# A change to a kernel

A Trainium2 kernel in raw Bass. Each change is traced through the code before it is run; then its result is given, and at the end why.

## The inputs

The reference program's inputs, by name, type and shape:

~~~text
L0_attn_hidden_states: float32 [2, 2048, 1024]
L0_attn_w_qkv: float32 [1536, 1024]
L0_attn_b_qkv: float32 [1536]
L0_attn_w_dense: float32 [1024, 1024]
L0_attn_b_dense: float32 [1024]
L0_ffn_W: float32 [1024, 1024]
L0_ffn_b: float32 [1024]
L0_ffn_A: float32 [1024, 32]
L0_ffn_Bmat: float32 [32, 1024]
L0_ffn_LiMEs: float32 [8, 32]
~~~

## The kernel

This version passes the check below. Parts that the changes do not touch are left out, as marked.

~~~python
from contextlib import ExitStack
import concourse.bass as bass
from concourse import mybir
ALU = mybir.AluOpType
ACT = mybir.ActivationFunctionType
F32 = mybir.dt.float32
F16 = mybir.dt.float16
BF16 = mybir.dt.bfloat16
AX = mybir.AxisListType
RMAX = bass.bass_isa.ReduceOp.max
P = 128
B, S, D = 2, 2048, 1024
KC = D // P
N_KV, QH, HD = 8, 4, 32
HALF = HD // 2
GROUPS = B * N_KV
TG = 512
STEPS = B * S // TG
E, RANK = 8, 32
NQK = N_KV * (QH + 1) * HD
NF = NQK // P
NV = N_KV * HD
NAT = E + RANK
W1N = NQK + NV + NAT
BLK, LOCAL, VERT = 64, 16, 8
NT = S // P
NCH = S // TG
SM_SCALE = 1.0 / HD
ALPHA_OVER_RANK = 16.0 / RANK
WS = 256.0
CS = 256.0
SHIFT = 2048.0
NEG = -1.0e30
LOWEST = -3.0e38
LN_EPS = 1e-5
SCALE_EPS = 1e-6
ONES_ROW = 256.0
PSUM_BANK = 512
STACK = 3 * HD
ZROWS = 3 * RANK + 3
VALUES_AT, SUMS_AT, SUMS_LAG = 1, 3, 1
def is_vertical(block):
    return (block + 1) % VERT == 0
def max_banks(t):
    banks = []
    if 2 * t + 1 < LOCAL:
        start, n = 0, P * (t + 1)
    else:
        start, n = BLK * (2 * t - LOCAL + 2), P * (LOCAL // 2)
    full, rest = n // PSUM_BANK, n % PSUM_BANK
    for seg in range(full):
        for h in range(QH):
            banks.append(dict(t=t, heads=[h], pieces=[(start + seg * PSUM_BANK, PSUM_BANK)], seg=seg,
                              mask="diagonal" if rest == 0 and seg == full - 1 else None))
    if rest:
        per = min(QH, PSUM_BANK // rest)
        for h in range(0, QH, per):
            banks.append(dict(t=t, heads=list(range(h, h + per)), pieces=[(start + full * PSUM_BANK, rest)],
                              seg=full, mask="diagonal"))
    if start > 0:
        oldest = 2 * t - LOCAL + 1
        pieces = [(BLK * oldest, BLK)]
        pieces += [(BLK * j, BLK) for j in range(oldest) if is_vertical(j)]
        banks.append(dict(t=t, heads=list(range(QH)), pieces=pieces, seg=full,
                          mask=None if is_vertical(oldest) else "late queries"))
    return banks
def key_units(c):
    per = TG // BLK
    units = []
    for j in range(min(NT, (c + 1) * TG // P)):
        lo, hi = max(per * c, 2 * j), min(per * c + per - 1, 2 * j + LOCAL)
        if is_vertical(2 * j + 1):
            hi = per * c + per - 1
        if lo > hi:
            continue
        far = max(0, hi - max(lo, 2 * j + LOCAL) + 1)
        units.append((j, lo, hi - lo + 1, 2 * j >= per * c, far))
    return sorted(units, key=lambda u: (-(u[2] == per), u[1], u[2] if u[1] == per * c else -u[2]))
def sum_groups(c):
    units = key_units(c)
    spans = [((lo - c * (TG // BLK)) * BLK, n * BLK) for _, lo, n, _, _ in units]
    groups, i = [], 0
    while i < len(units):
        a, wa = spans[i]
        if i + 1 < len(units):
            b, wb = spans[i + 1]
            start, end = max(a, b), min(a + wa, b + wb)
            if end - start >= 2 * BLK:
                direct = []
                for j, (x, w) in ((i, spans[i]), (i + 1, spans[i + 1])):
                    if x < start:
                        direct.append((j, x, start - x))
                    if x + w > end:
                        direct.append((j, end, x + w - end))
                groups.append(((i, i + 1), (start, end - start), direct))
                i += 2
                continue
        groups.append(((i,), None, [(i, a, wa)]))
        i += 1
    return groups
def max_stream():
    out, due = [], []
    for c in range(NCH):
        for t in range(c * NCH, c * NCH + TG // P):
            for bank in max_banks(t):
                out.append(("bank", bank))
                due = [(n - 1, d) for n, d in due]
                while due and due[0][0] == 0:
                    out.append(("row", due.pop(0)[1]))
        out.append(("fold", c))
        due.append((3, c))
    out += [("row", d) for _, d in due]
    return out
def bank_columns(bank):
    return len(bank["heads"]) * sum(w for _, w in bank["pieces"])
def attention_order():
    maxima = max_stream()
    units = [(c, i, u) for c in range(NCH) for i, u in enumerate(key_units(c))]
    total = sum(bank_columns(m[1]) for m in maxima if m[0] == "bank")
    done, row_at = 0, {}
    for kind, m in maxima:
        if kind == "bank":
            done += bank_columns(m)
        elif kind == "row":
            row_at[m] = done
    begin, at = {}, 0
    span = sum(QH * BLK * u[2] for _, _, u in units)
    for c, i, u in units:
        if i == 0:
            begin[c] = at * total / span
        at += QH * BLK * u[2]
    lead = max(row_at[c] - begin[c] for c in range(NCH)) + 10000
    ahead, done = 0, 0
    while done < lead:
        if maxima[ahead][0] == "bank":
            done += bank_columns(maxima[ahead][1])
        ahead += 1
    stream = [(0, m) for m in maxima[ahead:]] + [(1, m) for m in maxima] + [(2, m) for m in maxima[:ahead]]
    order, pos, taken, at = [], 0, 0, 0
    pending, sums_due = [], []
    for s in range(2):
        for c, i, u in units:
            for h in range(QH):
                if h == VALUES_AT and pending:
                    order += values_of(pending[0], sums_due)
                if h == SUMS_AT and pending:
                    pending.pop(0)
                    order += sums_of(sums_due, SUMS_LAG)
                order.append(("scores", s, c, i, u, h))
                at += BLK * u[2]
                while pos < len(stream) and taken < at * total / span:
                    g, (kind, m) = stream[pos]
                    order.append((kind, g, m))
                    if kind == "bank":
                        taken += bank_columns(m)
                    pos += 1
            pending.append((s, c, i, u))
    while pos < len(stream):
        g, (kind, m) = stream[pos]
        order.append((kind, g, m))
        pos += 1
    order += values_of(pending.pop(0), sums_due) + sums_of(sums_due, 0)
    return with_inversions(order), maxima[:ahead]
def with_inversions(order):
    out, due = [], []
    for o in order:
        out.append(o)
        if o[0] == "bank" and due:
            out.append(due.pop(0))
        elif o[0] == "totals":
            due += [("invert", o[1], o[2], piece) for piece in range(TG // P)] + [("split", o[1], o[2])]
    return out + due
def values_of(unit, sums_due):
    s, c, i, u = unit
    last = i == len(key_units(c)) - 1
    groups = sum_groups(c)
    for n, group in enumerate(groups):
        if group[0][-1] == i:
            sums_due.append([s, c, n, group, n == len(groups) - 1, -1])
    return [("values", s, c, i, u, last)] + ([("context", s, c)] if last else [])
def sums_of(sums_due, lag):
    out = []
    for due in sums_due:
        due[-1] += 1
    while sums_due and sums_due[0][-1] >= lag:
        s, c, n, group, last, _ = sums_due.pop(0)
        out.append(("sums", s, c, n, group, last))
        if last:
            out.append(("totals", s, c))
    return out
def mk_recurrent_d1(nc, x, w1, b_qk, b_v, w_out, b_out, b_ffn, adapter_out, limes, limes_t, rope, consts, out):
    q_parts = nc.dram_tensor("q_parts", [2, GROUPS + 1, P, S], F16).ap()
    k_parts = nc.dram_tensor("k_parts", [2, GROUPS + 1, HD, S], F16).ap()
    xt_parts = nc.dram_tensor("xt_parts", [2, STEPS, P, KC * TG], F16).ap()
    ctx_parts = nc.dram_tensor("ctx_parts", [2, GROUPS, NCH, P, TG], F16).ap()
    v_parts = nc.dram_tensor("v_parts", [GROUPS + 1, P, NT * HD], F32).ap()
    with ExitStack() as whole:
        def keep(name, shape, dt):
            return whole.enter_context(nc.sbuf_tensor(name, shape, dt))
        ident32 = keep("ident32", [P, P], F32)
        ident16 = keep("ident16", [P, P], F16)
        ident_bf = keep("ident_bf", [P, P], BF16)
        pair_odd = keep("pair_odd", [P, P], F32)
        mask_q = keep("mask_q", [P, P], BF16)
        mask_k = keep("mask_k", [P, P], BF16)
        mask_early = keep("mask_early", [P, BLK], BF16)
        mask_late = keep("mask_late", [P, BLK], BF16)
        zstack = keep("zstack", [P, B * S], F16)
        bstack = keep("bstack", [P, D], F16)
        banks = [whole.enter_context(nc.psum_tensor(f"bank{i}", [P, PSUM_BANK], F32)) for i in range(8)]
        with ExitStack() as stage:
            natural = stage.enter_context(nc.sbuf_tensor("natural", [P, B * NT, NAT], F32))
            project(nc, x, w1, b_qk, b_v, rope, consts, q_parts, k_parts, xt_parts, ident32, ident16,
                    ident_bf, pair_odd, mask_q, mask_k, mask_early, mask_late, v_parts, natural, banks)
            route(nc, limes, limes_t, adapter_out, b_ffn, natural, ident32, pair_odd, zstack, bstack, banks)
        with ExitStack() as stage:
            w_hi = stage.enter_context(nc.sbuf_tensor("w_hi", [P, 2 * KC, D], F16))
            w_lo = stage.enter_context(nc.sbuf_tensor("w_lo", [P, 2 * KC, D], F16))
            attend(nc, q_parts, k_parts, v_parts, ctx_parts, w_out, w_hi, w_lo, ident16, ident_bf,
                   mask_q, mask_k, mask_early, mask_late, banks)
            finish(nc, x, xt_parts, ctx_parts, w_hi, w_lo, zstack, bstack, b_out, out, banks)
def project(nc, x, w1, b_qk, b_v, rope, consts, q_parts, k_parts, xt_parts, ident32, ident16,
            ident_bf, pair_odd, mask_q, mask_k, mask_early, mask_late, v_parts, natural, banks):
    WP = P
    pieces = [(c, min(WP, W1N - c)) for c in range(0, W1N, WP)]
    TT = TG // P
    STAGES = 3
    with ExitStack() as ctx:
        def sb(name, shape, dt):
            return ctx.enter_context(nc.sbuf_tensor(name, shape, dt))
        def sem(name):
            return ctx.enter_context(nc.semaphore(name))
# ... lines 233 to 255 left out
        TURN, PROJ = banks[0:2], banks[2:6]
# ... lines 257 to 289 left out
        PADS = 5 * 16
        def wait_xt(eng, r, s):
            eng.wait_ge(xt_lo_done, LO0 + r * 2 * KC + (s + 1) * KC)
        TURN_AT = 2
# ... lines 294 to 314 left out
                    def store_xt(s):
                        sp.wait_ge(xt_lo_done, LO0 + r * 2 * KC + (s + 1) * KC)
                        for part, xt in enumerate((xt_hi, xt_lo)):
                            sp.dma_start(xt_parts[part, r * 2 + s],
                                         xt[s][:, :, :].rearrange("p k t -> p (k t)")).then_inc(xt_stored[s], 16)
# ... lines 320 to 343 left out
        @block.gpsimd
        def _(pool):
            nc.gpsimd.memset(zero16[:, :, :], 0.0)
            nc.gpsimd.memset(zero32[:, :, :], 0.0).then_inc(zeroed, 1)
            pool.sem_inc(rotated_done, RING0)
            with pool.Fori(0, B) as b:
                with pool.Fori(0, 2) as rr:
                    r = b * 2 + rr
                    for s in range(2):
                        for f in range(NF):
                            k = r * 2 * NF + s * NF + f
                            pool.wait_ge(parts_done, RING0 + k + 1)
                            pool.wait_ge(r_lo_done, k + 1)
                            nc.gpsimd.tensor_tensor(rotated[f % 2][:, :], by_cos[f % 2][:, :], by_sin[f % 2][:, :],
                                                    ALU.add).then_inc(rotated_done, 1)
# ... lines 359 to 374 left out
                    def deviate(s):
                        act.wait_ge(moments_done, r * 2 * TT + (s + 1) * TT)
                        nc.scalar.activation(deviation[:, :], moments[:, :, 1], ACT.Sqrt,
                                             bias=eps[:, 0:1]).then_inc(deviation_done, 1)
                    def split_xt(s, k):
                        if k == 0:
                            act.wait_ge(projected, r * 2 * (NF + TT) + (s + 1) * (NF + TT))
                            act.wait_ge(xt_stored[s], STORED0 + 32 * r)
                        act.wait_ge(turned, TURNED0 + r * 2 * KC + s * KC + k + 1)
                        nc.scalar.activation(xt_hi[s][:, k, :], TURN[k % 2][:, :], ACT.Copy).then_inc(xt_hi_done, 1)
                    def split_rotated(s, f):
                        act.wait_ge(rotated_done, RING0 + r * 2 * NF + s * NF + f + 1)
                        act.wait_ge(r_stored[f % 2], 64 + r * 64 * NF + s * 64 * (NF // 2) + 64 * (f // 2))
                        nc.scalar.activation(r_hi[f % 2][:, :], rotated[f % 2][:, :], ACT.Copy).then_inc(r_hi_done, 1)
                    def load_x(s):
                        act.wait_ge(turned, r * 2 * KC + (s + 1) * KC)
                        for t in range(TT):
                            act.dma_start(xin[:, t, :], x_v[r * 2 + s, t]).then_inc(x_loaded[t], 16)
# ... lines 393 to 412 left out
        def _(dve):
# ... lines 414 to 419 left out
            for dst, at, w in ((ident32, 0, P), (ident16, 0, P), (ident_bf, 0, P), (pair_odd, P, P),
                               (mask_q, 2 * P, P), (mask_k, 3 * P, P), (mask_early, 4 * P, BLK),
                               (mask_late, 4 * P + BLK, BLK)):
                nc.vector.tensor_copy(dst[:, :], cpack[:, at:at + w]).then_inc(c_ready, 1)
            for n, (c, w) in enumerate(pieces):
                dve.wait_ge(w_hi_done, n + 1)
# ... lines 426 to 450 left out
                    def split_xt(s, k):
                        dve.wait_ge(xt_hi_done, r * 2 * KC + s * KC + k + 1)
                        nc.vector.tensor_tensor(xt_lo[s][:, k, :], TURN[k % 2][:, :], xt_hi[s][:, k, :],
                                                ALU.subtract).then_inc(xt_lo_done, 1)
                    def split_rotated(s, f):
                        dve.wait_ge(r_hi_done, r * 2 * NF + s * NF + f + 1)
                        nc.vector.tensor_tensor(r_lo[f % 2][:, :], rotated[f % 2][:, :], r_hi[f % 2][:, :],
                                                ALU.subtract).then_inc(r_lo_done, 1)
# ... lines 459 to 494 left out
        def _(pe):
            pe.sem_inc(turned, TURNED0)
            pe.sem_inc(projected, PROJ0)
            pe.wait_ge(c_ready, 8)
            pe.wait_ge(w_lo_done, len(pieces))
            with pe.Fori(0, B) as b:
                with pe.Fori(0, 2) as rr:
                    r = b * 2 + rr
                    def turn(s, k):
                        if k == 0:
                            pe.wait_ge(xn_done, r * 2 * TT + (s + 1) * TT)
                        pe.wait_ge(xt_lo_done, r * 2 * KC + s * KC + k + 1)
                        for t in range(TT):
                            last = nc.tensor.transpose(TURN[k % 2][:, t * P:(t + 1) * P],
                                                       xin[:, t, k * P:(k + 1) * P], ident32[:, :])
                        last.then_inc(turned, 1)
                    for k in range(KC):
                        turn(0, k)
                    for s in range(2):
                        wait_xt(pe, r, s)
                        for i in range(NF + TT):
# ... lines 516 to 522 left out
                            for k in range(KC):
# ... lines 524 to 533 left out
                                for m, (stay, move) in enumerate(pairs):
                                    last = nc.tensor.matmul(dst, stay, move, start=(k == 0 and m == 0),
                                                            stop=(k == KC - 1 and m == 2))
                            last.then_inc(projected, 1)
def route(nc, limes, limes_t, adapter_out, b_ffn, natural, ident32, pair_odd, zstack, bstack, banks):
    NTOK = B * NT
    with ExitStack() as ctx:
        def sb(name, shape, dt):
            return ctx.enter_context(nc.sbuf_tensor(name, shape, dt))
        def sem(name):
            return ctx.enter_context(nc.semaphore(name))
# ... lines 545 to 577 left out
        def _(sp):
            sp.dma_start(lim[:, :], limes).then_inc(loaded, 16)
            sp.dma_start(lim_t[:, :], limes_t).then_inc(loaded, 16)
            sp.dma_start(amat[:, :], adapter_out).then_inc(loaded, 16)
            sp.dma_start(brow[:, :], b_ffn).then_inc(loaded, 16)
            sp.wait_ge(b_steps, 5)
            for i in range(3):
                sp.dma_start(bstack[3 * RANK + i:3 * RANK + i + 1, :], bparts[0:1, i, :]).then_inc(b_placed, 16)
            sp.wait_ge(b_placed, 48)
        @block.tensor
        def _(pe):
            pe.wait_ge(loaded, 64)
            for i in range(STEPS):
                for t in range(TG // P):
                    last = nc.tensor.matmul(banks[i][0:RANK, t * P:(t + 1) * P], natural[:, i * 4 + t, E:NAT],
                                            ident32[:, :], start=(t == 0), stop=(t == 3))
                last.then_inc(pe_step, 1)
            pe.wait_ge(act_step, STEPS)
            for t in range(NTOK):
                last = nc.tensor.matmul(banks[0][:, t * E:(t + 1) * E], z_t[:, t // 4, (t % 4) * P:(t % 4 + 1) * P],
                                        lim_t[:, :], start=(t == 0), stop=(t == NTOK - 1))
            last.then_inc(pe_step, 1)
            pe.wait_ge(dve_step, 2)
            nc.tensor.matmul(banks[1][:, :], pair_odd[:, :], both[:, :, :].rearrange("p a n -> p (a n)"),
                             start=True, stop=True).then_inc(pe_step, 1)
            pe.wait_ge(mixed, 1)
            for i in range(STEPS):
                for t in range(TG // P):
                    last = nc.tensor.matmul(banks[i][0:E, t * P:(t + 1) * P], weights[:, i * 4 + t, :],
                                            ident32[:, :], start=(t == 0), stop=(t == 3))
                last.then_inc(pe_step, 1)
            for i in range(STEPS):
                pe.wait_ge(act_step, STEPS + 3 + i)
# ... lines 611 to 613 left out
        def _(act):
            for i in range(STEPS):
                act.wait_ge(pe_step, i + 1)
                nc.scalar.activation(z_t[:, i, :], banks[i][0:RANK, :], ACT.Copy).then_inc(act_step, 1)
            act.wait_ge(reduced, 1)
            nc.scalar.activation(work[:, :, :], work[:, :, :], ACT.Exp).then_inc(act_step, 1)
            act.wait_ge(reduced, 2)
            nc.scalar.activation(logits[:, :, :], equal[:, :, :], ACT.Exp, scale=-2.0).then_inc(act_step, 1)
            for i in range(STEPS):
                act.wait_ge(pe_step, STEPS + 2 + i + 1)
                nc.scalar.activation(w_t[:, i, :], banks[i][0:E, :], ACT.Copy).then_inc(act_step, 1)
        @block.gpsimd
        def _(pool):
            pool.wait_ge(dve_step, 3)
            nc.gpsimd.partition_all_reduce(top_all[:, :], tops[:, :], P, RMAX).then_inc(zstacked, 1)
        @block.vector
        def _(dve):
            count = [0]
            def step(ins):
                count[0] += 1
                ins.then_inc(b_steps, 1)
                dve.wait_ge(b_steps, count[0])
            def wide(t):
                return t[:, :].unsqueeze(2).to_broadcast([P, NTOK, E])
# ... lines 638 to 671 left out
            step(nc.vector.scalar_tensor_tensor(work[:, :, :].rearrange("p t e -> p (t e)"),
                                                equal[:, :, :].rearrange("p t e -> p (t e)"), -2.0,
                                                probs[:, :, :].rearrange("p t e -> p (t e)"), ALU.mult, ALU.add))
            step(nc.vector.tensor_reduce(m2[:, :], work[:, :, :], AX.X, ALU.max))
            step(nc.vector.tensor_scalar(ties[:, :], ties[:, :], 2.0, None, ALU.is_ge))
            step(nc.vector.tensor_tensor(ties[:, :], ties[:, :], m1[:, :], ALU.mult))
            step(nc.vector.tensor_tensor(m2[:, :], m2[:, :], ties[:, :], ALU.max))
            nc.vector.tensor_tensor(equal[:, :, :], probs[:, :, :], wide(m2), ALU.subtract).then_inc(reduced, 1)
            dve.wait_ge(act_step, STEPS + 2)
            step(nc.vector.tensor_scalar(logits[:, :, :], logits[:, :, :], 1.0, None, ALU.add))
            step(nc.vector.reciprocal(logits[:, :, :], logits[:, :, :]))
            step(nc.vector.tensor_tensor(work[:, :, :], probs[:, :, :], logits[:, :, :], ALU.mult))
            step(nc.vector.tensor_reduce(m1[:, :], work[:, :, :], AX.X, ALU.add))
            step(nc.vector.tensor_scalar(m1[:, :], m1[:, :], 1e-9, None, ALU.add))
            step(nc.vector.reciprocal(m1[:, :], m1[:, :]))
            nc.vector.tensor_tensor(weights[:, :, :], work[:, :, :], wide(m1), ALU.mult).then_inc(mixed, 1)
            for i in range(STEPS):
                dve.wait_ge(pe_step, 2 * STEPS + 2 + i + 1)
                toks = slice(i * TG, (i + 1) * TG)
                step(nc.vector.scalar_tensor_tensor(zp[:, i % 2, :], banks[i][0:RANK, :], ALPHA_OVER_RANK,
                                                    z_t[:, i, :], ALU.mult, ALU.mult))
                step(nc.vector.tensor_copy(zstack[0:RANK, toks], zp[:, i % 2, :]))
                nc.vector.tensor_copy(zstack[2 * RANK:3 * RANK, toks], zp[:, i % 2, :])
                nc.vector.tensor_tensor(zstack[RANK:2 * RANK, toks], zp[:, i % 2, :], zstack[0:RANK, toks], ALU.subtract)
            nc.vector.tensor_copy(m1[:, :], m2[:, :]).then_inc(mixed, 1)
            dve.wait_ge(mixed, 2)
def attend(nc, q_parts, k_parts, v_parts, ctx_parts, w_out, w_hi, w_lo, ident16, ident_bf,
           mask_q, mask_k, mask_early, mask_late, banks):
    order, lead = attention_order()
    UNITS = len([1 for o in order if o[0] == "values"])
    BANKS = len([1 for o in order if o[0] in ("bank", "row")])
    LEAD_BANKS = len([1 for k, _ in lead if k in ("bank", "row")])
    LEAD_ROWS = len([1 for k, _ in lead if k == "row"])
    LEAD_FOLDS = len([1 for k, _ in lead if k == "fold"])
    MAXRING, SCORERING, PROBRING, ADDRING = 3, 3, 5, 2
    SUMS = [o for o in order if o[0] == "sums"]
    ADDS = [o for o in SUMS if o[4][1] is not None]
    STEPS2 = GROUPS // 2
    with ExitStack() as ctx:
        def sb(name, shape, dt):
            return ctx.enter_context(nc.sbuf_tensor(name, shape, dt))
        def sem(name):
            return ctx.enter_context(nc.semaphore(name))
        q_stack = [sb(f"q_stack{i}", [STACK + 1, QH, S], F16) for i in range(2)]
        k_stack = [sb(f"k_stack{i}", [STACK + 1, S], F16) for i in range(2)]
        v_slot = [sb(f"v_slot{i}", [P, NT, HD], F32) for i in range(2)]
        ones = sb("ones", [P, HD], F32)
        partial = [sb(f"partial{i}", [P, NCH, 3, QH * (TG // P)], F32) for i in range(2)]
        top = [sb(f"top{i}", [P, NCH, QH * (TG // P)], F32) for i in range(2)]
        shift = [sb(f"shift{i}", [P, NCH, QH * (TG // P)], F16) for i in range(2)]
        shift_row = [sb(f"shift_row{i}", [QH * (TG // P), P], F16) for i in range(2)]
        probs = [sb(f"probs{i}", [P, QH, TG], F32) for i in range(PROBRING)]
        pair = [sb(f"pair{i}", [P, QH, TG], F32) for i in range(ADDRING)]
        total = [sb(f"total{i}", [P, TG], F32) for i in range(2)]
        context = [sb(f"context{i}", [P, TG], F32) for i in range(2)]
        scaled = sb("scaled", [P, TG], F32)
        c_hi = [sb(f"c_hi{i}", [P, TG], F16) for i in range(2)]
        c_lo = [sb(f"c_lo{i}", [P, TG], F16) for i in range(2)]
        wst = sb("wst", [P, D], F32)
        MAXB, SCOREB, CTXB, SUMB = banks[0:3], banks[3:6], banks[6], banks[7]
        qk_loaded = [sem(f"qk_loaded{i}") for i in range(2)]
        set_up = sem("set_up")
# ... lines 734 to 738 left out
        score_full = sem("score_full")
        prob_done = sem("prob_done")
# ... lines 741 to 752 left out
        TILES = TG // P
        MAX0 = MAXRING
        PROB0 = SCORERING
        VAL0 = PROBRING
        CTX0 = 2
        PLACED = 16 * QH
        ROW0 = PLACED
        ONE0 = 1
        def group_of(r, g):
            return r * 2 + g
        def load_group(eng, slot, n):
            q = q_stack[slot]
            k = k_stack[slot]
            for row, part in enumerate((0, 1, 0)):
                for a in range(2):
                    at = row * HD + a * HALF
                    eng.dma_start(q[at:at + HALF, :, :],
                                  q_parts[part, n, a * QH * HALF:(a + 1) * QH * HALF, :].rearrange("(h r) t -> r h t", r=HALF)
                                  ).then_inc(qk_loaded[slot], 16)
            for row, part in enumerate((0, 0, 1)):
                eng.dma_start(k[row * HD:(row + 1) * HD, :], k_parts[part, n]).then_inc(qk_loaded[slot], 16)
            eng.dma_start(v_slot[slot][:, :, :].rearrange("p t d -> p (t d)"), v_parts[n]).then_inc(qk_loaded[slot], 16)
        LOADS = 10 * 16
        def unit_end(s, c):
            return sum(len(key_units(i)) for i in range(NCH)) * s + sum(len(key_units(i)) for i in range(c + 1))
        def prob_slot(unit):
            return unit % PROBRING
        def first_unit(s, c):
            return unit_end(s, c) - len(key_units(c))
        def sums_before(s, c):
            return len([1 for o in SUMS if (o[1], o[2]) < (s, c)])
        def freed_by(unit):
            adds = sums = 0
            before = unit - PROBRING
            a = 0
            for n, (_, s, c, _, (members, added, direct), _) in enumerate(SUMS):
                a += added is not None
                if before >= 0 and before in [first_unit(s, c) + m for m in members]:
                    if added is not None:
                        adds = a
                    if before in [first_unit(s, c) + m for m, _, _ in direct]:
                        sums = n + 1
            return adds, sums
        block = ctx.enter_context(nc.Block())
        @block.sync
        def _(sp):
            w_v = w_out.rearrange("(m p) d -> m p d", p=P)
            def load_weights(r, i):
                sp.wait_ge(wst_lo, ONE0 + 2 * r + i)
                sp.dma_start(wst[:, :], w_v[r * 2 + i]).then_inc(wst_loaded, 16)
            def store(r, s, c):
                k = (s * NCH + c) % 2
                sp.wait_ge(c_lo_done, CTX0 + r * 2 * NCH + s * NCH + c + 1)
                for part, half in enumerate((c_hi, c_lo)):
                    sp.dma_start(ctx_parts[part, group_of(r, s), c], half[k][:, :]).then_inc(c_stored[k], 16)
            def place_row(r, k, n, c, slot):
                sp.wait_ge(max_read, MAX0 + r * BANKS + k + 1)
                for h in range(QH):
                    sp.dma_start(q_stack[slot][STACK:STACK + 1, h, c * TG:(c + 1) * TG],
                                 shift_row[n % 2][h * TILES:(h + 1) * TILES, :]).then_inc(row_placed[n % 2], 16)
# ... lines 813 to 819 left out
            with sp.Fori(0, STEPS2) as r:
                sp.wait_ge(values_done, VAL0 + r * UNITS)
                load_group(sp, 1, r * 2 + 1)
                load_weights(r, 0)
                k, n = LEAD_BANKS, LEAD_ROWS
                for o in order:
# ... lines 826 to 834 left out
                    if o[0] == "context":
# ... lines 836 to 838 left out
                        if (s, c) == (0, NCH - 1):
                            sp.wait_ge(values_done, VAL0 + r * UNITS + UNITS // 2)
                            load_group(sp, 0, r * 2 + 2)
                store(r, 1, NCH - 1)
# ... lines 843 to 847 left out
        @block.gpsimd
        def _(pool):
            for i in range(2):
                nc.gpsimd.memset(k_stack[i][STACK:STACK + 1, :], SHIFT).then_inc(set_up, 1)
# ... lines 852 to 854 left out
            pool.sem_inc(c_stored[1], 32)
            def split(r, s, c):
                k = (s * NCH + c) % 2
                n = r * 2 * NCH + s * NCH + c + 1
                pool.wait_ge(context_out, CTX0 + n)
                pool.wait_ge(c_stored[k], 32 + r * 32 * NCH + 32 * ((s * NCH + c) // 2))
                pool.wait_ge(c_lo_done, CTX0 + n - 1)
                pool.wait_ge(inverted, r * 2 * NCH * TILES + (s * NCH + c + 1) * TILES)
                nc.gpsimd.tensor_tensor(c_hi[k][:, :], context[k][:, :], total[k][:, :], ALU.mult)
                nc.gpsimd.tensor_tensor(scaled[:, :], context[k][:, :], total[k][:, :], ALU.mult).then_inc(scaled_done, 1)
                pool.wait_ge(scaled_done, n)
                nc.gpsimd.tensor_tensor(c_lo[k][:, :], scaled[:, :], c_hi[k][:, :],
                                        ALU.subtract).then_inc(c_lo_done, 1)
            def add(r, a):
                _, s, c, n, (members, (start, width), _), _ = ADDS[a]
                at = [(key_units(c)[m][1] - c * (TG // BLK)) * BLK for m in members]
                units = [first_unit(s, c) + m for m in members]
                pool.wait_ge(prob_done, PROB0 + r * QH * UNITS + (units[1] + 1) * QH)
                pool.wait_ge(summed, ONE0 + r * len(SUMS) + (SUMS.index(ADDS[a - ADDRING]) + 1 if a >= ADDRING else 0))
                first, second = (probs[prob_slot(u)][:, :, start - x:start - x + width] for u, x in zip(units, at))
                nc.gpsimd.tensor_tensor(pair[a % ADDRING][:, :, 0:width], first, second, ALU.add).then_inc(pair_added, 1)
            with pool.Fori(0, STEPS2) as r:
                a = unit = 0
# ... lines 878 to 888 left out
        def _(act):
# ... lines 890 to 892 left out
            with act.Fori(0, STEPS2) as r:
                k = 0
                unit = -1
                for o in order:
                    if o[0] == "scores":
                        _, s, c, i, (j, lo, n, diagonal, far), h = o
                        if h == 0:
                            unit += 1
                            act.wait_ge(values_done, r * UNITS + max(unit + 1, VAL0))
                            adds, sums = freed_by(unit)
                            if adds or unit < PROBRING:
                                act.wait_ge(pair_added, ONE0 + r * len(ADDS) + adds)
                            if sums or unit < PROBRING:
                                act.wait_ge(summed, ONE0 + r * len(SUMS) + sums)
                        act.wait_ge(score_full, r * QH * UNITS + k + 1)
                        nc.scalar.activation(probs[prob_slot(unit)][:, h, 0:BLK * n], SCOREB[k % SCORERING][:, 0:BLK * n],
                                             ACT.Exp, scale=SM_SCALE).then_inc(prob_done, 1)
                        k += 1
                    elif o[0] == "context":
                        _, s, c = o
                        q = s * NCH + c
                        act.wait_ge(values_done, VAL0 + r * UNITS + unit_end(s, c))
                        act.wait_ge(c_lo_done, r * 2 * NCH + q + 1)
                        nc.scalar.activation(context[q % 2][:, :], CTXB[:, :], ACT.Copy).then_inc(context_out, 1)
                        if q in (1, 5):
                            i = q // 4
# ... lines 919 to 921 left out
                    elif o[0] == "totals":
                        _, s, c = o
                        q = s * NCH + c
                        act.wait_ge(summed, ONE0 + r * len(SUMS) + sums_before(s, c) + len(sum_groups(c)))
                        act.wait_ge(c_lo_done, r * 2 * NCH + q + 1)
                        nc.scalar.activation(total[q % 2][:, :], SUMB[:, :], ACT.Copy,
                                             scale=1.0 / CS).then_inc(total_out, 1)
        @block.vector
        def _(dve):
# ... lines 931 to 936 left out
            def take(r, k, bank, slot):
                t, c = bank["t"], bank["t"] // TILES
                heads = bank["heads"]
                w = sum(x for _, x in bank["pieces"])
                dve.wait_ge(max_full, r * BANKS + k + 1)
                dst = partial[slot][:, c, bank["seg"], heads[0] * TILES + t % TILES:heads[-1] * TILES + t % TILES + 1:TILES]
                src = MAXB[k % MAXRING][:, 0:len(heads) * w].rearrange("p (h w) -> p h w", w=w)
                nc.vector.tensor_reduce(dst, src, AX.X, ALU.max).then_inc(max_read, 1)
            def fold(r, k, c, slot, n):
                dve.wait_ge(max_read, MAX0 + r * BANKS + k)
                nc.vector.tensor_reduce(top[slot][:, c, :], partial[slot][:, c, :, :].rearrange("p s n -> p n s"),
                                        AX.X, ALU.max).then_inc(folded, 1)
                dve.wait_ge(folded, r * 2 * NCH + n + 1)
                nc.vector.tensor_scalar(shift[slot][:, c, :], top[slot][:, c, :], -1.0 / SHIFT, None,
                                        ALU.mult).then_inc(shift_done, 1)
            def row(r, k, n):
                dve.wait_ge(max_full, r * BANKS + k + 1)
                dve.wait_ge(row_placed[n % 2], PLACED * (NCH * r + n // 2) + ROW0)
                nc.vector.tensor_copy(shift_row[n % 2][:, :], MAXB[k % MAXRING][0:QH * TILES, 0:P]).then_inc(max_read, 1)
            dve.sem_inc(row_placed[0], ROW0)
            dve.sem_inc(row_placed[1], ROW0)
# ... lines 958 to 969 left out
            with dve.Fori(0, STEPS2) as r:
                k, n, f = LEAD_BANKS, LEAD_ROWS, LEAD_FOLDS
                for o in order:
# ... lines 973 to 982 left out
                    elif o[0] == "invert":
# ... lines 984 to 986 left out
                        if piece == 0:
                            dve.wait_ge(total_out, ONE0 + r * 2 * NCH + q + 1)
                        nc.vector.reciprocal(total[q % 2][:, now], total[q % 2][:, now]).then_inc(inverted, 1)
                        if piece == 0 and q in (1, 5):
                            i = q // 4
# ... lines 992 to 995 left out
        def _(pe):
# ... lines 997 to 999 left out
            def wait_max_bank(r, k):
                if isinstance(r, int):
                    if k >= MAXRING:
                        pe.wait_ge(max_read, k + 1)
                else:
                    pe.wait_ge(max_read, r * BANKS + max(k + 1, LEAD_BANKS + MAX0))
            def max_bank(r, k, bank, slot):
                dst = MAXB[k % MAXRING]
# ... lines 1008 to 1025 left out
                for m, (o, a, b) in enumerate(mms):
                    last = nc.tensor.matmul(o, a, b, start=(m == 0), stop=(m == len(mms) - 1), skip_group_check=True)
                last.then_inc(max_full, 1)
            def max_row(r, k, n, c, slot):
                wait_max_bank(r, k)
                pe.wait_ge(shift_done, r * 2 * NCH + n + 1)
                nc.tensor.matmul(MAXB[k % MAXRING][0:QH * TILES, 0:P], shift[slot][:, c, :], ident16[:, :], start=True,
                                 stop=True).then_inc(max_full, 1)
            def scores(r, k, s, u, h):
                j, lo, n, diagonal, far = u
                dst = SCOREB[k % SCORERING]
                pe.wait_ge(prob_done, r * QH * UNITS + max(k + 1, PROB0))
                mms = [(dst[:, 0:BLK * n], k_stack[s][:, j * P:(j + 1) * P], q_stack[s][:, h, lo * BLK:(lo + n) * BLK])]
                if diagonal:
                    mms.append((dst[:, 0:P], ident_bf[:, :], mask_k[:, :]))
                if far:
                    mms.append((dst[:, BLK * (n - far):BLK * n].rearrange("p (a w) -> p a w", w=BLK), ident_bf[:, :],
                                mask_early[:, :].unsqueeze(1).to_broadcast([P, far, BLK])))
                for m, (o, a, b) in enumerate(mms):
                    last = nc.tensor.matmul(o, a, b, start=(m == 0), stop=(m == len(mms) - 1), skip_group_check=True)
                last.then_inc(score_full, 1)
            def products(r, unit, s, c, i, u, last_of_chunk):
                j, lo, n, diagonal, far = u
                at = (lo - c * (TG // BLK)) * BLK
                pe.wait_ge(prob_done, PROB0 + r * QH * UNITS + (unit + 1) * QH)
                if i == 0:
                    pe.wait_ge(context_out, CTX0 + r * 2 * NCH + s * NCH + c)
                for h in range(QH):
                    last = nc.tensor.matmul(CTXB[h * HD:(h + 1) * HD, at:at + BLK * n], v_slot[s][:, j, :],
                                            probs[prob_slot(unit)][:, h, 0:BLK * n], start=(i == 0),
                                            stop=last_of_chunk, skip_group_check=True, tile_position=(0, h * HD))
                last.then_inc(values_done, 1)
            def sums(r, a, s, c, n, group, last_of_chunk):
                members, added, direct = group
                if n == 0:
                    pe.wait_ge(total_out, ONE0 + r * 2 * NCH + s * NCH + c)
                if added is not None:
                    pe.wait_ge(pair_added, ONE0 + r * len(ADDS) + a + 1)
                pieces = [] if added is None else [(pair[a % ADDRING], 0, *added)]
                for m, start, width in direct:
                    at = (key_units(c)[m][1] - c * (TG // BLK)) * BLK
                    pieces.append((probs[prob_slot(first_unit(s, c) + m)], start - at, start, width))
                for x, (src, at, start, width) in enumerate(pieces):
                    for h in range(QH):
                        last = nc.tensor.matmul(SUMB[h * HD:(h + 1) * HD, start:start + width], ones[:, :],
                                                src[:, h, at:at + width], start=(n == 0 and x == 0),
                                                stop=last_of_chunk and x == len(pieces) - 1,
                                                skip_group_check=True, tile_position=(0, h * HD))
                last.then_inc(summed, 1)
            pe.wait_ge(qk_loaded[0], LOADS)
            k = n = 0
            for kind, m in lead:
                if kind == "bank":
                    max_bank(0, k, m, 0)
                    k += 1
                elif kind == "row":
                    max_row(0, k, n, m, 0)
                    k += 1
                    n += 1
            with pe.Fori(0, STEPS2) as r:
                k, n = LEAD_BANKS, LEAD_ROWS
                kk = 0
                unit = a = 0
                seen = set()
                for o in order:
                    if o[0] == "bank":
                        if o[1] > 0 and o[1] not in seen:
                            seen.add(o[1])
                            pe.wait_ge(qk_loaded[o[1] % 2], LOADS * r + (LOADS if o[1] == 1 else 2 * LOADS))
                        max_bank(r, k, o[2], o[1] % 2)
                        k += 1
# ... lines 1097 to 1115 left out
def finish(nc, x, xt_parts, ctx_parts, w_hi, w_lo, zstack, bstack, b_out, out, banks):
    TT, NH = TG // P, D // PSUM_BANK
    PAIRS = TT * NH
    with ExitStack() as ctx:
        def sb(name, shape, dt):
            return ctx.enter_context(nc.sbuf_tensor(name, shape, dt))
        def sem(name):
            return ctx.enter_context(nc.semaphore(name))
# ... lines 1124 to 1131 left out
        GATEB, DENSEB = banks[0:4], banks[4:8]
# ... lines 1133 to 1144 left out
        LOADS = 16 * (2 + 2 * N_KV)
# ... lines 1146 to 1163 left out
        @block.gpsimd
        def _(pool):
            pool.sem_inc(result_done, RESULTS0)
            with pool.Fori(0, STEPS // 2) as r:
                for n in range(2 * PAIRS):
                    s, t, half = n // PAIRS, n % PAIRS // NH, n % NH
                    if n % PAIRS == 0:
                        pool.wait_ge(xres_loaded[s], 16 * r + 16)
                    pool.wait_ge(stored[n % 2], 16 + r * 16 * PAIRS + 16 * (n // 2))
                    pool.wait_ge(gated_done, RING2 + r * 2 * PAIRS + n + 1)
                    nc.gpsimd.tensor_tensor(result[n % 2][:, :], gated[n % 2][:, :],
                                            xres[s][:, t, half * PSUM_BANK:(half + 1) * PSUM_BANK],
                                            ALU.add).then_inc(result_done, 1)
# ... lines 1177 to 1183 left out
                def store(n):
                    act.wait_ge(result_done, RESULTS0 + r * 2 * PAIRS + n + 1)
                    s, t, half = n // PAIRS, n % PAIRS // NH, n % NH
                    act.dma_start(o_v[r * 2 + s, t][:, half * PSUM_BANK:(half + 1) * PSUM_BANK],
                                  result[n % 2][:, :]).then_inc(stored[n % 2], 16)
# ... lines 1189 to 1216 left out
        def _(pe):
            pe.sem_inc(dense_full, FULL0)
            with pe.Fori(0, STEPS // 2) as r:
                for n in range(2 * PAIRS):
# ... lines 1221 to 1233 left out
                    for k in range(KC):
                        for m, (part, w) in enumerate(((0, w_hi), (0, w_lo), (1, w_hi))):
                            last = nc.tensor.matmul(DENSEB[n % 4][:, :], ct[s][part][:, k, toks], w[:, k, cols],
                                                    start=(k == 0 and m == 0), stop=(k == KC - 1 and m == 2))
                    last.then_inc(dense_full, 1)
def kernel(L0_attn_hidden_states, L0_attn_w_qkv, L0_attn_b_qkv, L0_attn_w_dense, L0_attn_b_dense,
           L0_ffn_W, L0_ffn_b, L0_ffn_A, L0_ffn_Bmat, L0_ffn_LiMEs):
# ... lines 1241 to 1258 left out
    rope = np.stack([np.tile(cos, (2 * QH, 1)), np.concatenate([np.tile(sin, (QH, 1)), np.tile(-sin, (QH, 1))])], axis=1)
# ... lines 1260 to 1280 left out
    args = [nc.dram_tensor(name, a.shape, F32, kind="ExternalInput").ap() for name, a in arrays.items()]
    out = nc.dram_tensor("out", (B * S, D), F32, kind="ExternalOutput").ap()
# ... lines 1283 to 1286 left out
~~~

## The check

Each version is built for the chip and then run in the instruction-level simulator with its race detector on. The run must end, and the outputs must be finite and agree with the reference within bounds. A version can fail by a data race, a semaphore race, a deadlock, NaN or inf, wrong values, a read of memory that it has not written, or a refusal by the build. The simulator fills memory that was never written with NaN and refuses most reads of bytes that still belong to an earlier tile.

## Change 1, to the kernel above

~~~diff
--- before.py
+++ after.py
@@ -38,7 +38,8 @@
 PSUM_BANK = 512
 STACK = 3 * HD
 ZROWS = 3 * RANK + 3
-VALUES_AT, SUMS_AT, SUMS_LAG = 1, 3, 1
+MAXRING, SCORERING, PROBRING, ADDRING = 3, 3, 5, 2
+HOP, PLACING, LEAD, PACE_SLACK = 180.0, 4000.0, 10000, 0
 def is_vertical(block):
     return (block + 1) % VERT == 0
 def max_banks(t):
@@ -113,6 +114,24 @@
     return out
 def bank_columns(bank):
     return len(bank["heads"]) * sum(w for _, w in bank["pieces"])
+def work_of(kind, item):
+    if kind == "bank":
+        columns = bank_columns(item)
+        return 0.42 * columns + (56 if item["mask"] else 0) + 20, 1.04 * columns + 70
+    if kind == "row":
+        return 60, 150
+    if kind == "fold":
+        return 0, 250
+    if kind == "scores":
+        _, _, n, diagonal, far = item
+        return 27 * n + 27 * far + (56 if diagonal else 0), 54 * n + 60
+    if kind == "values":
+        return 117 * item[2], 0
+    if kind == "sums":
+        _, added, direct = item
+        added = added[1] if added else 0
+        return 1.83 * (added + sum(w for _, _, w in direct)), 9.0 * added + 80
+    raise ValueError(kind)
 def attention_order():
     maxima = max_stream()
     units = [(c, i, u) for c in range(NCH) for i, u in enumerate(key_units(c))]
@@ -129,65 +148,119 @@
         if i == 0:
             begin[c] = at * total / span
         at += QH * BLK * u[2]
-    lead = max(row_at[c] - begin[c] for c in range(NCH)) + 10000
+    lead = max(row_at[c] - begin[c] for c in range(NCH)) + LEAD
     ahead, done = 0, 0
     while done < lead:
         if maxima[ahead][0] == "bank":
             done += bank_columns(maxima[ahead][1])
         ahead += 1
     stream = [(0, m) for m in maxima[ahead:]] + [(1, m) for m in maxima] + [(2, m) for m in maxima[:ahead]]
-    order, pos, taken, at = [], 0, 0, 0
-    pending, sums_due = [], []
-    for s in range(2):
-        for c, i, u in units:
-            for h in range(QH):
-                if h == VALUES_AT and pending:
-                    order += values_of(pending[0], sums_due)
-                if h == SUMS_AT and pending:
-                    pending.pop(0)
-                    order += sums_of(sums_due, SUMS_LAG)
-                order.append(("scores", s, c, i, u, h))
-                at += BLK * u[2]
-                while pos < len(stream) and taken < at * total / span:
-                    g, (kind, m) = stream[pos]
-                    order.append((kind, g, m))
-                    if kind == "bank":
-                        taken += bank_columns(m)
-                    pos += 1
-            pending.append((s, c, i, u))
-    while pos < len(stream):
-        g, (kind, m) = stream[pos]
-        order.append((kind, g, m))
-        pos += 1
-    order += values_of(pending.pop(0), sums_due) + sums_of(sums_due, 0)
-    return with_inversions(order), maxima[:ahead]
-def with_inversions(order):
-    out, due = [], []
-    for o in order:
-        out.append(o)
-        if o[0] == "bank" and due:
-            out.append(due.pop(0))
-        elif o[0] == "totals":
-            due += [("invert", o[1], o[2], piece) for piece in range(TG // P)] + [("split", o[1], o[2])]
-    return out + due
-def values_of(unit, sums_due):
-    s, c, i, u = unit
-    last = i == len(key_units(c)) - 1
-    groups = sum_groups(c)
-    for n, group in enumerate(groups):
-        if group[0][-1] == i:
-            sums_due.append([s, c, n, group, n == len(groups) - 1, -1])
-    return [("values", s, c, i, u, last)] + ([("context", s, c)] if last else [])
-def sums_of(sums_due, lag):
-    out = []
-    for due in sums_due:
-        due[-1] += 1
-    while sums_due and sums_due[0][-1] >= lag:
-        s, c, n, group, last, _ = sums_due.pop(0)
-        out.append(("sums", s, c, n, group, last))
-        if last:
-            out.append(("totals", s, c))
-    return out
+    scores = [(s, c, i, u, h) for s in range(2) for c, i, u in units for h in range(QH)]
+    order, inversions = [], []
+    pe = act = dve = pool = 0.0
+    read, exps, unit_exps = [0.0] * MAXRING, [0.0] * SCORERING, {}
+    values, sums, free = [], [], {}
+    placed, shifted = {}, {}
+    pos = at = taken = 0
+    n_scores = n_values = n_adds = 0
+    unit_at = {(s, c, i): n for n, (s, c, i) in
+               enumerate((s, c, i) for s in range(2) for c, i, _ in units)}
+    add_free, out_at = [0.0] * ADDRING, [0.0, 0.0]
+    while at < len(scores) or pos < len(stream) or values or sums:
+        options = []
+        if at < len(scores):
+            s, c, i, u, h = scores[at]
+            ready = max(exps[-SCORERING], free.get(unit_at[s, c, i] - PROBRING, 0.0) - 700)
+            blocked = any(m == ("row", c) and g == s for g, m in stream[pos:])
+            ready = max(ready, placed.get((s, c), 0.0))
+            pace = n_scores * total / span + PACE_SLACK
+            before = unit_at[s, c, i] - PROBRING
+            blocked = blocked or before >= n_values or any(
+                before == unit_at[x[1], x[2], m] for x in sums for m in x[4][0])
+            if not blocked:
+                options.append((ready, 2 if taken >= pace - PACE_SLACK else 3, "scores"))
+        if pos < len(stream):
+            g, (kind, m) = stream[pos]
+            ready = read[-MAXRING] if kind != "fold" else 0.0
+            if kind == "row":
+                ready = max(ready, shifted[g, m])
+            options.append((ready, 3 if n_scores * total / span <= taken else 2, "max"))
+        if values:
+            options.append((values[0][0], 1, "values"))
+        if sums:
+            options.append((sums[0][0], 0, "sums"))
+        now = [o for o in options if o[0] <= pe]
+        ready, _, kind = min(now, key=lambda o: (o[1], o[0])) if now else min(options, key=lambda o: (o[0], o[1]))
+        pe = max(pe, ready)
+        if kind == "scores":
+            mine, next_one = work_of("scores", u)
+            pe += mine
+            act = max(act, pe + HOP) + next_one
+            exps.append(act + HOP)
+            order.append(("scores", s, c, i, u, h))
+            at += 1
+            n_scores += BLK * u[2]
+            if h == QH - 1:
+                unit_exps[s, c, i] = act + HOP
+                values.append((act + HOP, s, c, i, u))
+                for n, group in enumerate(sum_groups(c)):
+                    if group[0][-1] == i:
+                        wait = max(unit_exps[s, c, i], pool, add_free[-ADDRING])
+                        if group[1] is not None:
+                            pool = wait + work_of("sums", group)[1]
+                            for m in group[0]:
+                                free[unit_at[s, c, m]] = pool + HOP
+                        sums.append((pool + HOP if group[1] is not None else act + HOP, s, c, n, group))
+                        if group[1] is not None:
+                            add_free.append(pool + 3000)
+        elif kind == "max":
+            g, (kind, m) = stream[pos]
+            pos += 1
+            mine, next_one = work_of(kind, m)
+            pe += mine
+            order.append((kind, g, m))
+            dve = max(dve, pe + HOP) + next_one
+            if kind == "fold":
+                shifted[g, m] = dve + HOP
+                continue
+            read.append(dve + HOP)
+            if kind == "bank":
+                taken += bank_columns(m)
+            else:
+                placed[g, m] = dve + PLACING
+            if inversions:
+                o = inversions.pop(0)
+                order.append(o)
+                if o[0] == "invert":
+                    dve += 870
+                else:
+                    pool = max(pool, dve) + 3500
+        elif kind == "values":
+            _, s, c, i, u = values.pop(0)
+            pe = max(pe, out_at[0] if i == 0 else 0.0) + work_of("values", u)[0]
+            n_values += 1
+            k = unit_at[s, c, i]
+            free[k] = max(free.get(k, 0.0), pe + HOP)
+            last = i == len(key_units(c)) - 1
+            order.append(("values", s, c, i, u, last))
+            if last:
+                order.append(("context", s, c))
+                act = max(act, pe + HOP) + 480
+                out_at[0] = act + HOP
+        else:
+            _, s, c, n, group = sums.pop(0)
+            pe = max(pe, out_at[1] if n == 0 else 0.0) + work_of("sums", group)[0]
+            for m, _, _ in group[2]:
+                k = unit_at[s, c, m]
+                free[k] = max(free.get(k, 0.0), pe + HOP)
+            last = n == len(sum_groups(c)) - 1
+            order.append(("sums", s, c, n, group, last))
+            if last:
+                order.append(("totals", s, c))
+                act = max(act, pe + HOP) + 480
+                out_at[1] = act + HOP
+                inversions += [("invert", s, c, piece) for piece in range(TG // P)] + [("split", s, c)]
+    return order + inversions, maxima[:ahead]
 def mk_recurrent_d1(nc, x, w1, b_qk, b_v, w_out, b_out, b_ffn, adapter_out, limes, limes_t, rope, consts, out):
     q_parts = nc.dram_tensor("q_parts", [2, GROUPS + 1, P, S], F16).ap()
     k_parts = nc.dram_tensor("k_parts", [2, GROUPS + 1, HD, S], F16).ap()
@@ -703,7 +776,6 @@
     LEAD_BANKS = len([1 for k, _ in lead if k in ("bank", "row")])
     LEAD_ROWS = len([1 for k, _ in lead if k == "row"])
     LEAD_FOLDS = len([1 for k, _ in lead if k == "fold"])
-    MAXRING, SCORERING, PROBRING, ADDRING = 3, 3, 5, 2
     SUMS = [o for o in order if o[0] == "sums"]
     ADDS = [o for o in SUMS if o[4][1] is not None]
     STEPS2 = GROUPS // 2
~~~

### Trace

1. The diff, in order.
 - Constants: `VALUES_AT, SUMS_AT, SUMS_LAG` go. The ring sizes `3, 3, 5, 2` move to module level with the same values. `HOP, PLACING, LEAD, PACE_SLACK` are new.
 - `work_of`: a Python cost estimate that emits no instruction.
 - `attention_order`: the fixed interleaving becomes a list scheduler that picks scores, max items, values and sums. `with_inversions`, `values_of` and `sums_of` go. Inversions now follow banks or rows.
 - `attend`: the local ring line goes.
 No buffer, semaphore, shape or wait changes. Only the positions in `order` change, and every engine walks that list.

2. Names. `MAXRING` and the others are read in `attend` as globals with unchanged values. No printed line uses the removed names or helpers.

3. Sizes. `key_units` gives 4, 8, 12 and 13 units, with 20, 52, 69 and 77 blocks. So there are 37 units per group, UNITS = 74 and span = 218*256 = 55808. The max banks hold 54272 columns per group.

4. Can the scheduler crash on `shifted[g, m]`, with a fold in the lead and its row outside? `row_at` is 6656, 19968, 37376, 54272 and `begin` is about 0, 4979, 17925, 35103. The largest difference is 19451, so lead is about 29451. The lead loop stops after 29696 columns, inside t = 10. The fold of chunk 1 falls at 18432 columns and its row at 19968, both inside the lead. The next fold comes at 35840, outside together with its row. No KeyError follows.

5. Can `options` be empty? Scores are blocked only by a row still in `stream[pos:]`, by `before >= n_values`, or by a pending sums entry. Each case leaves another option: max, values or sums. The loop ends.

6. Is a probs slot overwritten too early? For unit 5, `before` is 0, so values of unit 0 and any sums using it must already be in `order`. ACT still waits on `values_done`, and on `pair_added` and `summed` through `freed_by(unit)`, which is rebuilt from the new SUMS. Sums are appended in unit order and popped from the front, so the index arithmetic holds for first, middle (unit 40, before 35) and last (73, before 68).

7. Can sums read probs before the exponentials land? In `sums`, a group with an addition waits on `pair_added`, and the pool waited for all `prob_done` of the second member, so its direct pieces are covered too. A group with `added is None` has no wait on `prob_done`; it leans on `products` of that unit, earlier on TensorE, which waits for `(unit + 1) * QH`. The old order guaranteed that. The new one gives sums priority 0 and values priority 1, and a single's sums entry is created with the same ready time, `act + HOP`.

8. Which groups are single? Chunks 0 and 1 pair completely. In chunk 2 the sorted widths are six of 8, then 1, 3, 5, 6, 4, 2: widths 1 and 3 overlap by only 64 columns, so index 6 is single, and index 11 is left over. In chunk 3 indices 6, 7 and 12 are single. The hazard is real if one reaches the front of `sums` before its values are picked.

9. The model's clock for those. Sums pop first in, first out, and each single follows a pair whose ready time includes the pool addition. For 512 columns that is 9*512 + 80 = 4688 after the second member's exponentials.
 - Chunk 2, index 6 (width 1): a few hundred ns of scores and banks after index 5. Its values become ready well before 4688 and outrank scores and max.
 - Chunk 3, index 6 (width 8): TensorE work per full unit is about 864 + 936 + 470 + 940 = 3210, so its values are ready some 1400 before the pair's sums. Index 7 (width 1) follows shortly.
 - Indices 11 and 12 (width 2) follow a pair adding 256 columns, 2384; their work is roughly 800.
 The longest single pick is about 940, so values are taken first on this estimate. The order is not enforced by a line; the margin is the pool's slowness. The exact trip is not simulated here, so a residue remains.

10. Does ACT stall at `context` or `totals`? Both wait `c_lo_done` for q + 1. With the preset CTX0 = 2 that means splits up to q - 2. Five banks or rows after `totals(q - 2)` emit its four inverts and split. At q = 5, `totals(3)` falls early in chunk 4, which brings about 10 banks, and chunk 5 more than 20. The split precedes the context in `order`. The last chunk's inversions are appended at the end, and the next trip's first context needs only split 6 of the trip before.

11. Can the pool block at an addition? `add` waits for the sums two additions earlier. Score positions require only sums already emitted, and sums pop in order, so nothing TensorE must issue before that earlier sums entry needs the waiting addition. The pool's loop over `order` and parts of the SP loop are left out; the position of each add is not visible.

12. Do rows and loads keep their places? A score is blocked until the row of its (s, c) is out of the stream, so `place_row` comes earlier in SP's list. All group 0 maxima therefore precede `scores(0, 3)`, and `load_group(sp, 0, ...)` waits for UNITS // 2 values, so neither maxima nor scores of group 0 still read slot 0. Group 2 maxima are the last 29696 of 108544 columns, far after `context(0, 3)` at the pace enforced, and TensorE waits for `qk_loaded` before them. The Trainium skill's DMA page says that only the full semaphore count shows that data landed; these waits use the whole `LOADS`.

13. PSUM. CTXB and SUMB start flags still fall on the first unit and first group of a chunk, in FIFO order, after `context_out` and `total_out`. The Trainium skill's PSUM page has a first matmul clear a bank over the quadrants it writes; each head has its own quadrant, and the following pieces come in the same order as before. The rings MAXB and SCOREB keep their waits `max_read` and `prob_done`.

14. Weighing. Ring reuse, row placement and inversion dependencies point backwards in `order`, by the guards or by the counts above. The riskiest access is the direct TensorE read of probs by a single-member sums group. It is covered by the `prob_done` wait in `products` as long as values are scheduled first, which the estimated ready times give with a margin of about 1400. If one trip inverted, a data race would be met first. The forecast is a pass, with that race as the main alternative.

Verdict before the run: it passes the check (chance of passing: 66 in 100).

### Result

The version failed with a data race.

~~~text
RaceCondition: Single-core race (core 0)
WRITE(probs1) without proper synchronization with prior op READ(probs1) which is PE instruction #3801, but this WRITE is only synchronized with PE instructions through #3790.
Prior Instruction I-8251 :  PE Matmult out=[dt.float32@bank7_set+32768:[[512, 32], [1, 64]]] in=[dt.float32@probs1_set+1024:[[2048, 128], [1, 64]], dt.float32@ones_set:[[32, 128], [1, 32]]] start_tensor_calc=False stop_tensor_calc=False tile_size=(128, 32) tile_position=(0, 64) 
Current Instruction I-4405 : ACT Activation wait:S[score_full]>=R[Activation_tmp_4402] out=[dt.float32@probs1_set+1024:[[2048, 128], [1, 64]]] in=[dt.float32@bank3_set:[[512, 128], [1, 64]], 0, 0.03125, 0] func=ActivationFunctionType.Exp  update:S[prob_done]++1
~~~

## Trying a fix

Steps 7 and 8 named it; step 9's estimate failed. The 64-column probs1 write fits only unit 31, chunk 3 index 7; PE #3801 is its single group's third head. The tied ready times favoured sums. Emitting values first restores `products`' wait for every single group.

~~~diff
--- before.py
+++ after.py
@@ -188,5 +188,5 @@
         if values:
             options.append((values[0][0], 1, "values"))
-        if sums:
+        if sums and unit_at[sums[0][1], sums[0][2], sums[0][4][0][-1]] < n_values:
             options.append((sums[0][0], 0, "sums"))
         now = [o for o in options if o[0] <= pe]
~~~

`unit_at` and `n_values` both count units over the two groups, so a sums entry now follows the values of its last member, whose `prob_done` wait covers the direct read. While sums is held, its values are still queued, so `options` stays non-empty. Last values and `context` also precede `totals`. The remaining risk is a second ordering fault, perhaps against the unprinted pool or SP lines, that this race hid. Chance of passing: 82 in 100.

The patched version passed the check.

The run confirms that emitting a group's last values before its sums removes the reported race and that no other fault showed; the patched version was not run on a chip. The patch cures the fault by order. The branches of TensorE's loop over `order` that call `products` and `sums` are left out, so it is inferred that they issue in the order listed; the passing run fits this. Its condition holds paired sums too, which already wait on `pair_added`, so the scheduler loses that choice. `sums` still has no `prob_done` wait of its own; such a wait for single groups would be another cure.

## Why change 1 failed

The deciding rule is that a read on one engine of what another engine writes needs a wait that orders it after the write, either of its own or earlier in the reader's queue. The wait may be on the writer's semaphore or reach the write through another engine, as `pair_added` does for the paired groups. Before the change, `order += values_of(pending[0], sums_due)` put the covering wait first.

A chip is exposed too: the overview page of the Trainium skill says that engines synchronise only through semaphores, so the sum could take old contents of the slot (not run).

The trace in hindsight. Step 7 found the right lines, but step 9 closed them on a cost estimate: "values are taken first on this estimate". It named no wait that would force this, and said itself that the order "is not enforced by a line".

Its estimate also assumed that each single "follows a pair". Index 7 of chunk 3 follows the single index 6, so once the sums of pair (4, 5) and of index 6 have left the queue, nothing holds the sums of index 7 behind its own values: both have the same ready time, and sums has the better priority. "Index 7 (width 1) follows shortly" was never computed: scores can be delayed by max items and by the `free` and `exps` terms.

The key `key=lambda o: (o[1], o[0])`, which puts priority before ready time, and the missing wait were both printed. Step 14 then called a margin of about 1400 cover, though it was only the model's own time. The group lists of step 8 and the unit counts of step 3 hold. The patched version forces the order that step 9 only estimated.

To carry over. When a new scheduler reorders work that relied on an earlier instruction's wait, check that every consumer still has its own wait or that the order is forced; a modelled time margin closes nothing.
